# A change to a kernel

A Trainium2 kernel in raw Bass. Each change is traced through the code before it is run; then its result is given, and at the end why.

## The inputs

From the reference program:

~~~python
kernel_name = 'mk_seq_postln_d1_jaxref_r4_f06ab0'
_drawn_inputs = setup_inputs
def setup_inputs(seed: int=0):
    np.random.seed(seed)
    _w = jnp.asarray
    def _L0_attn_setup():
        import jax, jax.numpy as jnp
        import numpy as np
        D_MODEL = 256
        D_STATE = 128
        BATCH = 16
        SEQ = 512
        LN_EPS = 1e-05
        key = jax.random.key(seed)
        ks = jax.random.split(key, 4)
        x = jax.random.normal(ks[0], (BATCH, SEQ, D_MODEL), dtype=jnp.float32)
        A = jax.random.normal(ks[1], (D_STATE, D_STATE), dtype=jnp.float32) * 0.01
        B = jax.random.normal(ks[2], (D_STATE, D_MODEL), dtype=jnp.float32) * 0.01
        C = jax.random.normal(ks[3], (D_MODEL, D_STATE), dtype=jnp.float32) * 0.01
        D = jnp.ones((D_MODEL,), dtype=jnp.float32)
        gamma = jnp.ones((D_MODEL,), dtype=jnp.float32)
        beta = jnp.zeros((D_MODEL,), dtype=jnp.float32)
        return {'x': x, 'A': A, 'B': B, 'C': C, 'D': D, 'gamma': gamma, 'beta': beta}
    _L0_attn_in = _L0_attn_setup()
    def _L0_ffn_setup():
        import jax, jax.numpy as jnp
        import numpy as np
        B, S, H = (2, 1024, 256)
        I = 128
        E = 8
        TOPK = 2
        NGROUP = 2
        TOPK_GROUP = 1
        ROUTED_SCALE = 1.0
        def _silu(x):
            return x * jax.nn.sigmoid(x)
        key = jax.random.key(seed)
        ks = jax.random.split(key, 9)
        def w(k, shape, s=0.05):
            return jax.random.normal(k, shape, dtype=jnp.float32) * s
        return {'hidden_states': jax.random.normal(ks[0], (B, S, H), dtype=jnp.float32), 'router_weight': w(ks[1], (E, H)), 'correction_bias': w(ks[2], (E,)), 'w_gate': w(ks[3], (E, H, I)), 'w_up': w(ks[4], (E, H, I)), 'w_down': w(ks[5], (E, I, H)), 'sw_gate': w(ks[6], (H, I)), 'sw_up': w(ks[7], (H, I)), 'sw_down': w(ks[8], (I, H))}
    _L0_ffn_in = _L0_ffn_setup()
    _d = {'L0_attn_x': _L0_attn_in['x'], 'L0_attn_A': _L0_attn_in['A'], 'L0_attn_B': _L0_attn_in['B'], 'L0_attn_C': _L0_attn_in['C'], 'L0_attn_D': _L0_attn_in['D'], 'L0_attn_gamma': _L0_attn_in['gamma'], 'L0_attn_beta': _L0_attn_in['beta'], 'L0_ffn_router_weight': _L0_ffn_in['router_weight'], 'L0_ffn_correction_bias': _L0_ffn_in['correction_bias'], 'L0_ffn_w_gate': _L0_ffn_in['w_gate'], 'L0_ffn_w_up': _L0_ffn_in['w_up'], 'L0_ffn_w_down': _L0_ffn_in['w_down'], 'L0_ffn_sw_gate': _L0_ffn_in['sw_gate'], 'L0_ffn_sw_up': _L0_ffn_in['sw_up'], 'L0_ffn_sw_down': _L0_ffn_in['sw_down']}
    _x0 = _d['L0_attn_x']
    _d['L0_attn_x'] = jax.random.normal(jax.random.fold_in(jax.random.key(seed), 1), (2, 2048, 256), dtype=_x0.dtype)
    del _x0
    return _d
def setup_inputs(seed=0):
    import zlib
    import numpy as np
    out = dict(_drawn_inputs(seed))
    spreads = {'L0_attn_D': (1.0, 0.2), 'L0_attn_gamma': (1.0, 0.2), 'L0_attn_beta': (0.0, 0.1)}
    factors = {'L0_attn_A': 8.0, 'L0_attn_B': 6.224, 'L0_attn_C': 5.965}
    for name, (base, spread) in spreads.items():
        noise = np.random.default_rng([zlib.crc32(name.encode()), seed]).standard_normal(out[name].shape)
        drawn = base * np.exp(spread * noise) if base else spread * noise
        out[name] = jnp.asarray(drawn.astype(out[name].dtype))
    for name, factor in factors.items():
        out[name] = (out[name] * factor).astype(out[name].dtype)
    return out
~~~

## The kernel

This version passes the check below. Parts that the changes do not touch are left out, as marked.

~~~python
from contextlib import ExitStack
import concourse.bass as bass
from concourse import mybir
ALU = mybir.AluOpType
ACT = mybir.ActivationFunctionType
F32 = mybir.dt.float32
F16 = mybir.dt.float16
I32 = mybir.dt.int32
AX_X = mybir.AxisListType.X
RMAX = bass.bass_isa.ReduceOp.max
P = 128
LN_EPS = 1e-5
MET = 2.0 ** -20
def ssm_moe_kernel(nc, x, A, B, C, D, gamma, beta, router_weight, correction_bias,
                   w_gate, w_up, w_down, sw_gate, sw_up, sw_down, out):
    NB, S, DM = x.shape
    NS = A.shape[0]
    E, _, I = w_gate.shape
    KT = DM // P
    L = NB * S // P
    NCH = P // NB
    WARM = 4
    T4 = 4
    G = L // T4
    GT = T4 * P
    E1 = E + 1
    EPG = E // 2
    assert NS == P and I == P and DM == 2 * P and L % (2 * T4) == 0
    XS = 2.0 ** 11
    WTOP = 14
    CS = 2.0 ** 14
    with ExitStack() as ctx:
        def sb(name, shape, dt=F32):
            return ctx.enter_context(nc.sbuf_tensor(name, shape, dt))
        def sem(name):
            return ctx.enter_context(nc.semaphore(name))
        xres = sb("xres", [P, L, DM])
        xskip = sb("xskip", [P, L, DM])
        xT = sb("xT", [P, KT, L, P])
        states = sb("states", [P, L, P])
# ... lines 41 to 47 left out
        ident = sb("ident", [P, P])
# ... lines 49 to 53 left out
        AT = sb("AT", [P, NS])
        BT = sb("BT", [P, KT, NS])
        CT = sb("CT", [P, KT, P])
        rwT = sb("rwT", [P, KT, E])
        rw16 = sb("rw16", [P, 2, KT, E], F16)
# ... lines 59 to 65 left out
        wg16 = sb("wg16", [P, 2, E1, KT, I], F16)
        wu16 = sb("wu16", [P, 2, E1, KT, I], F16)
# ... lines 68 to 78 left out
        gstates = late[:, 6 * GT:7 * GT].rearrange("p (t c) -> p t c", t=T4)
        x2 = wg[:, :, :, :].rearrange("p e k i -> p (e k i)")[:, 0:2 * T4 * DM].rearrange("p (a t d) -> p a t d", a=2, t=T4)
# ... lines 81 to 87 left out
        x2T = sb("x2T", [P, 2, 2, KT, GT], F16)
# ... lines 89 to 91 left out
        more, both = sb("more", [P, T4, E // 2]), sb("both", [P, T4, E // 2])
# ... lines 93 to 98 left out
        combT = sb("combT", [2 * E, GT], F16)
        pick = sb("pick", [2 * E, E, P], F16)
        bank = [ctx.enter_context(nc.psum_tensor(f"bank{i}", [P, 512], F32)) for i in range(8)]
        ps_scan = bank[0:2]
        ps_xT, ps_mats = bank[2:6], bank[6:8]
        ps_g, ps_u, ps_y = bank[0:2], bank[2:4], bank[4:6]
        ps_comb, ps_misc = bank[6], bank[7]
        ps_misc16 = ps_misc[:, :].bitcast(F16)
        x_in = [sem(f"x_in{i}") for i in range(L // T4)]
        AB_in, Cr_in, vecs_in = sem("AB_in"), sem("Cr_in"), sem("vecs_in")
        w_in = [sem(f"w_in{i}") for i in range(3)]
        const_step, consts = sem("const_step"), sem("consts")
        AB_turned, AB_done, Cr_turned, Cr_done = sem("AB_turned"), sem("AB_done"), sem("Cr_turned"), sem("Cr_done")
        xT_turned, xT_done = sem("xT_turned"), sem("xT_done")
        seed_clear, scan_mm, scan_tanh = sem("seed_clear"), sem("scan_mm"), sem("scan_tanh")
        met_step, met_part, met_all, met_known = sem("met_step"), sem("met_part"), sem("met_all"), sem("met_known")
        fb_mm, fb_tanh, fb_kept = sem("fb_mm"), sem("fb_tanh"), sem("fb_kept")
        runs_done = sem("runs_done")
        skip_done, res_done = sem("skip_done"), sem("res_done")
        wmax_part, wmax_known, wstep, weights_ready = sem("wmax_part"), sem("wmax_known"), sem("wstep"), sem("weights_ready")
        w_high = [sem(f"w_high{i}") for i in range(4)]
        def ahead_sems(prefix):
            names = ("c_done y1_done st1_done mv1_done scaled1 z1_done st2_done mv2_done x2_ready "
                     "rstd1_ready rstd2_ready x2_turned x2_high x2_low logits_done th_done choice_step").split()
            return {name: sem(prefix + name) for name in names}
        main, again = ahead_sems(""), ahead_sems("again_")
        again_up, again_rstd_step = sem("again_up"), sem("again_rstd_step")
        gstates_ready, rstd_step, rstd3_ready = sem("gstates_ready"), sem("rstd_step"), sem("rstd3_ready")
        route_step, comb_turned, combT_ready = sem("route_step"), sem("comb_turned"), sem("combT_ready")
        up_done, silu_done, gu_done, cb_done, h_done, h_high, h_low, down_done = (
            sem("up_done"), sem("silu_done"), sem("gu_done"), sem("cb_done"), sem("h_done"),
            sem("h_high"), sem("h_low"), sem("down_done"))
# ... lines 131 to 135 left out
        pairs = [c * T4 // 2 + j for c in chunks for j in range(T4 // 2)]
        WEIGHT_LOADS = [
# ... lines 138 to 140 left out
             sw_up.rearrange("(k p) i -> p k i", p=P), wu[:, 0, :, :]),
            (w_down.rearrange("e i d -> i e d"), wd[:, 1:E1, :], sw_down, wd[:, 0, :])]
        NVEC = 4
        PE_AT = {5: 0, 7: 1, 19: 5, 22: 6, 26: 7}
        ACT_AT = {20: 6, 23: 7, 27: 8}
        CHOICE_STEPS, STEPS = 8, 10
        block = ctx.enter_context(nc.Block())
        @block.sync
        def _(sp):
            def load_x(n):
                c = chunks[n]
                sp.dma_start(xres[:, c * T4:(c + 1) * T4, :], x_dram[:, c * T4:(c + 1) * T4, :]).then_inc(x_in[c], 16)
# ... lines 153 to 172 left out
            def send(g):
                sp.wait_ge(out_ready, (g + 1) * T4)
                sp.dma_start(out_dram[:, bass.ds(g * T4, T4), :], xskip[:, bass.ds(g * T4, T4), :]).then_inc(out_sent, 16)
# ... lines 176 to 179 left out
        def _(pe):
# ... lines 181 to 186 left out
            def turn_Cr():
                pe.wait_ge(Cr_in, 16 * 2)
                for k in range(KT):
                    pe.transpose(ps_mats[1][:, k * P:(k + 1) * P], C_sb[:, k, :], ident[:, :])
                for k in range(KT):
                    last = pe.transpose(ps_mats[1][:, KT * P + k * E:KT * P + (k + 1) * E], rw_sb[:, k * P:(k + 1) * P],
                                        ident[0:E, 0:E])
                last.then_inc(Cr_turned, 1)
            def turn_x(n):
                pair = pairs[n]
                pe.wait_ge(x_in[pair * 2 // T4], 16)
                if n >= 4:
                    pe.wait_ge(xT_done, n - 3)
                for k in range(KT):
                    for j in range(2):
                        last = pe.transpose(ps_xT[n % 4][:, (k * 2 + j) * P:(k * 2 + j + 1) * P],
                                            xres[:, pair * 2 + j, k * P:(k + 1) * P], ident[:, :])
                last.then_inc(xT_turned, 1)
            def drive(s, tile):
                for k in range(KT):
                    pe.matmul(ps_scan[s % 2][:, 0:P], BT[:, k, :], xT[:, k, tile, :], start=(k == 0), stop=False)
            def scan_step(s, tiles, before):
                if s:
                    pe.wait_ge(scan_tanh, s)
                pe.matmul(ps_scan[s % 2][:, 0:P], AT[:, :], before, start=False, stop=True).then_inc(scan_mm, 1)
                if s + 1 < len(tiles):
                    drive(s + 1, tiles[s + 1])
            turn_x(0)
            turn_x(1)
            pe.wait_ge(AB_done, 1)
            pe.wait_ge(seed_clear, 2)
            seeds = seed[:, :, :].rearrange("p b c -> p (b c)")
            tiles = list(range(L - WARM, L)) + 2 * list(range(L))
            turned = 2
            pe.wait_ge(xT_done, 1)
            drive(0, tiles[0])
            for s in range(WARM + L):
                tile = tiles[s]
                if s + 1 < WARM:
                    pe.wait_ge(xT_done, 1 + (s + 1) // 2)
                elif tile % 2 == 1 and tiles[s + 1] < L - WARM:
                    pe.wait_ge(xT_done, 3 + tiles[s + 1] // 2)
                scan_step(s, tiles, seeds if s in (0, WARM) else run_state[:, (s - 1) % 2, :])
                if s < 2 or (tile % 2 == 1 and turned < len(pairs)):
                    turn_x(turned)
                    turned += 1
                elif s == 2:
                    turn_Cr()
            def piece(e, g, par, sems):
                if e in (0, 1):
                    if e == 0:
                        if not isinstance(g, int) or g:
                            pe.wait_ge(combT_ready, g)
                        else:
                            pe.wait_ge(Cr_done, 2)
                    else:
                        pe.wait_ge(sems["y1_done"], g * 2 + 1)
                    if not isinstance(g, int) or g:
                        pe.wait_ge(gstates_ready, g)
                        src = gstates
                    else:
                        src = states
                    for j in range(2):
                        last = pe.matmul(ps_misc[:, j * DM:(j + 1) * DM], src[:, 2 * e + j, :],
                                         CT[:, :, :].rearrange("p k d -> p (k d)"), start=True, stop=True)
                        last.then_inc(sems["c_done"], 1)
                elif e in (5, 6):
                    half = e - 5
                    if half == 0:
                        pe.wait_ge(sems["x2_ready"], (g + 1) * T4)
                    else:
                        pe.wait_ge(sems["x2_low"], g * 2 + 1)
                    for k in range(KT):
                        for j in range(2):
                            last = pe.transpose(ps_misc[:, (k * 2 + j) * P:(k * 2 + j + 1) * P],
                                                x2[:, par, 2 * half + j, k * P:(k + 1) * P], ident[:, :])
                    last.then_inc(sems["x2_turned"], 1)
                elif e == 7:
                    pe.wait_ge(sems["x2_low"], g * 2 + 2)
                    for t in range(T4):
                        n = 0
                        for px, pw in ((0, 0), (0, 1), (1, 0)):
                            for k in range(KT):
                                last = pe.matmul(ps_misc[:, t * E:(t + 1) * E], x2T[:, par, px, k, t * P:(t + 1) * P],
                                                 rw16[:, pw, k, :], start=(n == 0), stop=(n == 3 * KT - 1))
                                n += 1
                    last.then_inc(sems["logits_done"], 1)
            def up_products(e, par, b):
                for ps, w in ((ps_g[b], wg16), (ps_u[b], wu16)):
                    m = 0
                    for k in range(KT):
                        for pw, px in ((0, 0), (0, 1), (1, 0)):
                            last = pe.matmul(ps[:, :], w[:, pw, e, k, :], x2T[:, par, px, k, :],
                                             start=(m == 0), stop=(m == 3 * KT - 1))
                            m += 1
                return last
            def up(g, e, par, b):
                n = g * E1 + e
                if not isinstance(n, int) or n >= 2:
                    pe.wait_ge(gu_done, n - 1)
                if e == 0:
                    pe.wait_ge(main["x2_low"], g * 2 + 2)
                up_products(e, par, b).then_inc(up_done, 1)
            for i in range(L):
                s = WARM + L + i
                scan_step(s, tiles, seeds if i == 0 else states[:, i - 1, :])
                if i in PE_AT:
                    piece(PE_AT[i], 0, 0, main)
            pe.wait_ge(weights_ready, 4)
            pe.wait_ge(scan_tanh, len(tiles))
            up(0, 0, 0, 0)
            pe.wait_ge(met_known, 1)
            runs_met = pe.value_load(met[0:1, 0:1], min_val=0, max_val=1)
            with pe.If(runs_met == 0):
                with pe.Fori(0, NCH) as c:
                    with pe.Fori(0, L // 2) as l:
                        for j in range(2):
# ... lines 304 to 308 left out
                            pe.matmul(ps_scan[j][:, 0:NB], AT[:, :], fb_state[:, 1 - j, :],
                                      start=False, stop=True).then_inc(fb_mm, 1)
                pe.wait_ge(fb_kept, NCH * L)
                for e in range(E1):
                    piece(e, 0, 0, again)
                up_products(0, 0, 0).then_inc(again_up, 1)
            pe.sem_inc(runs_done, 1)
            def turn_comb(g):
                pe.wait_ge(route_step, (g + 1) * STEPS)
                for t in range(T4):
                    last = pe.transpose(ps_misc16[0:2 * E, t * P:(t + 1) * P],
                                        comb[:, t, :, :].rearrange("p a e -> p (a e)"), ident16[:, :])
                last.then_inc(comb_turned, 1)
            def spread_comb(g, e):
                if e == 1:
                    pe.wait_ge(combT_ready, g + 1)
                if e > 1 or not isinstance(g, int) or g:
                    pe.wait_ge(h_done, g * E + (e - 1))
                pe.matmul(ps_comb[:, :], pick[:, e - 1, :], combT[:, :], start=True, stop=True).then_inc(cb_done, 1)
            def down(g, e):
                pe.wait_ge(h_low, g * E1 + (e + 1))
                if e == 0 and (not isinstance(g, int) or g):
                    pe.wait_ge(z2_done, 2 * g)
                for t in range(T4):
                    for m, (ph, pw) in enumerate(((0, 0), (0, 1), (1, 0))):
                        last = pe.matmul(ps_y[t // 2][:, (t % 2) * DM:(t % 2 + 1) * DM],
                                         h16[:, e % 3, ph, t * P:(t + 1) * P], wd16[:, pw, e, :],
                                         start=(e == 0 and t % 2 == 0 and m == 0),
                                         stop=(e == E1 - 1 and m == 2), skip_group_check=True)
                last.then_inc(down_done, 1)
            def group(g, par, first=False, final=False):
                for e in range(E1):
                    b = (par + e) % 2
                    if e:
                        spread_comb(g, e)
                    if e < E1 - 1:
                        up(g, e + 1, par, 1 - b)
                    elif not final:
                        up(g + 1, 0, 1 - par, 1 - b)
                    if e:
                        down(g, e - 1)
                    else:
                        turn_comb(g)
                        if not first:
                            down(g - 1, E1 - 1)
                    if not final:
                        piece(e, g + 1, 1 - par, main)
            pe.sem_inc(runs_done, 1)
            group(0, 0, first=True)
            group(1, 1)
            with pe.Fori(1, G // 2 - 1) as two:
# ... lines 360 to 365 left out
        def _(act):
            def piece(e, g, par, sems):
                if e in (6, 7):
                    half = e - 6
                    act.wait_ge(sems["x2_turned"], g * 2 + half + 1)
                    nc.scalar.activation(
                        x2T[:, par, 0, :, half * 2 * P:(half + 1) * 2 * P],
                        ps_misc[:, :].rearrange("p (k t) -> p k t", k=KT), ACT.Copy, scale=XS).then_inc(sems["x2_high"], 1)
                elif e == 8:
                    act.wait_ge(sems["logits_done"], g + 1)
                    if not isinstance(g, int) or g:
                        act.wait_ge(sems["choice_step"], g * CHOICE_STEPS)
                    nc.scalar.activation(th[:, :, :], ps_misc[:, 0:T4 * E].rearrange("p (t e) -> p t e", t=T4),
                                         ACT.Tanh, scale=l_un[:, 0:1]).then_inc(sems["th_done"], 1)
            act.wait_ge(seed_clear, 1)
            nc.scalar.activation(act_warm[:, :], seed[:, 0, 0:1], ACT.Silu)
            def step(s, dst):
                act.wait_ge(scan_mm, s + 1)
                nc.scalar.activation(dst, ps_scan[s % 2][:, 0:P], ACT.Tanh).then_inc(scan_tanh, 1)
            for s in range(WARM + L):
                if s in (WARM - 1, WARM + L - 1):
                    act.wait_ge(scan_mm, s + 1)
                    nc.scalar.activation(seed[:, :, 1:NCH],
                                         ps_scan[s % 2][:, 0:P].rearrange("p (b c) -> p b c", b=NB)[:, :, 0:NCH - 1],
                                         ACT.Tanh).then_inc(scan_tanh, 1)
                else:
                    step(s, run_state[:, s % 2, :])
            for i in range(L):
                step(WARM + L + i, states[:, i, :])
                if i in ACT_AT:
                    piece(ACT_AT[i], 0, 0, main)
            act.wait_ge(met_known, 1)
            runs_met = act.value_load(met[0:1, 0:1], min_val=0, max_val=1)
            with act.If(runs_met == 0):
                act.sem_inc(fb_tanh, 1)
                with act.Fori(0, NCH) as c:
                    with act.Fori(0, L // 2) as l:
                        for j in range(2):
                            act.wait_ge(fb_mm, c * L + l * 2 + (j + 1))
                            nc.scalar.activation(states[:, l * 2 + j, :].rearrange("p (b c) -> p c b", b=NB)[:, c, :],
                                                 ps_scan[j][:, 0:NB], ACT.Tanh).then_inc(fb_kept, 1)
                            nc.scalar.activation(fb_state[:, j, :], ps_scan[j][:, 0:NB], ACT.Tanh).then_inc(fb_tanh, 1)
                for e in range(E1):
                    piece(e, 0, 0, again)
                act.wait_ge(again_up, 1)
            def silu(g, e, b):
                n = g * E1 + e
                act.wait_ge(up_done, n + 1)
                if not isinstance(n, int) or n >= 2:
                    act.wait_ge(gu_done, n - 1)
                nc.scalar.activation(sg[:, b, :], ps_g[b][:, :], ACT.Silu, scale=g_un[:, 0:1]).then_inc(silu_done, 1)
            def high(g, e, b):
                n = g * E1 + e
# ... lines 419 to 425 left out
            def group(g, par, final=False):
                for e in range(E1):
                    silu(g, e, (par + e) % 2)
                    if e == E1 - 1 and not final:
                        piece(e, g + 1, 1 - par, main)
                    if e == 0:
                        act.wait_ge(comb_turned, g + 1)
                        if not isinstance(g, int) or g:
                            act.wait_ge(cb_done, g * E)
                        nc.scalar.activation(combT[:, :], ps_misc16[0:2 * E, 0:GT], ACT.Copy).then_inc(combT_ready, 1)
                    high(g, e, (par + e) % 2)
                    if e < E1 - 1 and not final:
                        piece(e, g + 1, 1 - par, main)
# ... lines 439 to 446 left out
        def _(dve):
# ... lines 448 to 452 left out
            UN = 2.0 ** -WTOP / XS
            HS = 2.0 ** 15 / (DM * DM * 4)
            WEIGHTS = [
# ... lines 456 to 459 left out
            def greatest(i):
                nc.vector.tensor_reduce(wmax[:, i:i + 1], WEIGHTS[i][1], AX_X, ALU.max,
                                        apply_absolute_value=True).then_inc(wmax_part, 1)
            def scales():
                dve.wait_ge(wmax_known, 1)
                nc.vector.tensor_scalar(wpow[:, :], wmax_all[:, :], 2.0 ** -60, None, ALU.max).then_inc(wstep, 1)
                dve.wait_ge(wstep, 1)
                nc.vector.tensor_scalar(wpow[:, :].bitcast(I32), wpow[:, :].bitcast(I32), 0x7F800000, None,
                                        ALU.bitwise_and).then_inc(wstep, 1)
                dve.wait_ge(wstep, 2)
                nc.vector.tensor_scalar(wscale[:, :].bitcast(I32), wpow[:, :].bitcast(I32), -1.0,
                                        float((2 * 127 + WTOP) << 23), ALU.mult, ALU.add).then_inc(wstep, 1)
                nc.vector.tensor_scalar(g_un[:, :], wpow[:, 0:1], UN, None, ALU.mult).then_inc(wstep, 1)
                nc.vector.tensor_scalar(l_un[:, :], wpow[:, 2:3], 0.5 * UN, None, ALU.mult).then_inc(wstep, 1)
                nc.vector.tensor_scalar(y_un[:, 1:2], wpow[:, 3:4], wpow[:, 0:1], 2.0 ** -WTOP / HS, ALU.mult, ALU.mult).then_inc(wstep, 1)
                dve.wait_ge(wstep, 6)
                nc.vector.tensor_scalar(u_un[:, 0:1], wscale[:, 0:1], 2.0 ** -WTOP * UN * HS, None, ALU.mult).then_inc(wstep, 1)
                nc.vector.tensor_scalar(u_un[:, 1:2], wscale[:, 0:1], 2.0 ** -WTOP * UN * HS / CS, None, ALU.mult).then_inc(wstep, 1)
                nc.vector.tensor_scalar(y_un[:, 0:1], y_un[:, 1:2], wpow[:, 1:2], None, ALU.mult).then_inc(wstep, 1)
                dve.wait_ge(wstep, 9)
            def split(i):
                _, flat, parts = WEIGHTS[i]
                nc.vector.tensor_scalar(parts[:, 0, :], flat, wscale[:, i:i + 1], None, ALU.mult).then_inc(w_high[i], 1)
                dve.wait_ge(w_high[i], 1)
                nc.vector.scalar_tensor_tensor(parts[:, 1, :], flat, wscale[:, i:i + 1], parts[:, 0, :],
                                               ALU.mult, ALU.subtract).then_inc(weights_ready, 1)
            def between(n):
                if n == 3:
                    dve.wait_ge(Cr_turned, 1)
                    nc.vector.tensor_copy(rwT[:, :, :].rearrange("p k n -> p (k n)"),
                                          ps_mats[1][:, KT * P:KT * P + KT * E]).then_inc(Cr_done, 1)
                    nc.vector.tensor_copy(CT[:, :, :].rearrange("p k n -> p (k n)"),
                                          ps_mats[1][:, 0:KT * P]).then_inc(Cr_done, 1)
                    dve.wait_ge(Cr_done, 1)
                    greatest(2)
                elif n in (5, 7, 9):
                    i = (n - 5) // 2
                    dve.wait_ge(w_in[i], 16 * 2)
                    greatest((0, 1, 3)[i])
                elif n == 11:
                    scales()
                    split(2)
                elif n == 13:
                    split(0)
            for n, pair in enumerate(pairs):
                dve.wait_ge(xT_turned, n + 1)
                nc.vector.tensor_copy(xT[:, :, pair * 2:pair * 2 + 2, :].rearrange("p k j c -> p k (j c)"),
                                      ps_xT[n % 4][:, :].rearrange("p (k j) -> p k j", k=KT)).then_inc(xT_done, 1)
                between(n)
            split(1)
            split(3)
            def stats(k, g, src, st_sem, mv_sem, t0, t1):
                for t in range(t0, t1):
                    nc.vector.bn_stats(st[:, k, t, :], src(t)).then_inc(st_sem, 1)
                dve.wait_ge(st_sem, g * T4 + t1)
                nc.vector.memset(carrier[:, :], 0.0)
                for t in range(t0, t1):
                    nc.vector.bn_aggr(mv[:, k, t, :], st[:, k, t, :]).then_inc(mv_sem, 1)
            def piece(e, g, par, sems):
                if e in (1, 2):
                    e -= 1
                    dve.wait_ge(sems["c_done"], g * T4 + 2 * (e + 1))
                    nc.vector.tensor_tensor(y1[:, 2 * e:2 * e + 2, :], ps_misc[:, :].rearrange("p (j d) -> p j d", j=2),
                                            xskip[:, bass.ds(g * T4 + 2 * e, 2), :], ALU.add).then_inc(sems["y1_done"], 1)
                    dve.wait_ge(sems["y1_done"], g * 2 + (e + 1))
                    stats(0, g, lambda t: y1[:, t, :], sems["st1_done"], sems["mv1_done"], 2 * e, 2 * e + 2)
                elif e == 3:
                    dve.wait_ge(sems["mv1_done"], (g + 1) * T4)
                    for t in range(T4):
                        nc.vector.scalar_tensor_tensor(y1[:, t, :], y1[:, t, :], mv[:, 0, t, 0:1], gamma_bc[:, :],
                                                       ALU.subtract, ALU.mult).then_inc(sems["scaled1"], 1)
                    dve.wait_ge(sems["rstd1_ready"], g + 1)
                    for t in range(T4):
                        dve.wait_ge(sems["scaled1"], g * T4 + (t + 1))
                        nc.vector.scalar_tensor_tensor(y1[:, t, :], y1[:, t, :], rstd[:, 0, 1, t:t + 1],
                                                       xres[:, g * T4 + t, :], ALU.mult, ALU.add).then_inc(sems["z1_done"], 1)
                elif e == 4:
                    dve.wait_ge(sems["z1_done"], (g + 1) * T4)
                    stats(1, g, lambda t: y1[:, t, :], sems["st2_done"], sems["mv2_done"], 0, T4)
                elif e == 5:
                    dve.wait_ge(sems["rstd2_ready"], g + 1)
                    dve.wait_ge(sems["mv2_done"], (g + 1) * T4)
                    for t in range(T4):
                        nc.vector.tensor_scalar(x2[:, par, t, :], y1[:, t, :], mv[:, 1, t, 0:1],
                                                rstd[:, 1, 1, t:t + 1], ALU.subtract, ALU.mult).then_inc(sems["x2_ready"], 1)
                elif e in (6, 7):
                    half = e - 6
                    dve.wait_ge(sems["x2_high"], g * 2 + half + 1)
                    nc.vector.scalar_tensor_tensor(
                        x2T[:, par, 1, :, half * 2 * P:(half + 1) * 2 * P],
                        ps_misc[:, :].rearrange("p (k t) -> p k t", k=KT), XS,
                        x2T[:, par, 0, :, half * 2 * P:(half + 1) * 2 * P], ALU.mult, ALU.subtract).then_inc(sems["x2_low"], 1)
# ... lines 552 to 554 left out
                def then(ins):
                    nonlocal done
                    done += 1
                    ins.then_inc(sems["choice_step"], 1)
                    dve.wait_ge(sems["choice_step"], g * CHOICE_STEPS + done)
# ... lines 560 to 579 left out
            def weigh(g):
                done = 0
                def then(ins):
                    nonlocal done
                    done += 1
                    ins.then_inc(route_step, 1)
                    dve.wait_ge(route_step, g * STEPS + done)
                then(tt(level[:, :, :, :], level[:, :, :, :], lower[:, :, :].unsqueeze(1).to_broadcast([P, T4, E, E]), ALU.mult))
                then(tt(ahead[:, :, :, :], ahead[:, :, :, :], level[:, :, :, :], ALU.add))
                then(nc.vector.tensor_reduce(rank[:, :, :], ahead[:, :, :, :], AX_X, ALU.add))
                flat = [v[:, :, :].rearrange("p t e -> p (t e)") for v in (kept, rank, score)]
                then(nc.vector.scalar_tensor_tensor(flat[0], flat[1], 2.0, flat[2], ALU.is_lt, ALU.mult))
                then(nc.vector.tensor_reduce(total[:, :, 0], kept[:, :, :], AX_X, ALU.add))
                then(ts(total[:, :, 1], total[:, :, 0], 1e-20, 1.0 / CS, ALU.add, ALU.mult))
                then(nc.vector.reciprocal(total[:, :, 0], total[:, :, 1]))
                then(tt(kept[:, :, :], kept[:, :, :], total[:, :, 0:1].to_broadcast([P, T4, E]), ALU.mult))
                if not isinstance(g, int) or g:
                    dve.wait_ge(comb_turned, g)
                then(nc.vector.tensor_copy(comb[:, :, 0, :], kept[:, :, :]))
                then(tt(comb[:, :, 1, :], kept[:, :, :], comb[:, :, 0, :], ALU.subtract))
                assert done == STEPS, done
            dve.wait_ge(res_done, L // T4)
            dve.wait_ge(weights_ready, 4)
            for e in range(E1):
                piece(e, 0, 0, main)
            choose(0, main)
            dve.wait_ge(scan_tanh, WARM + 2 * L)
            nc.vector.tensor_tensor(met_diff[:, :, :],
                                    states[:, L - 1, :].rearrange("p (b c) -> p b c", b=NB)[:, :, 0:NCH - 1],
# ... lines 609 to 650 left out
            def group(g, par, first=False, final=False):
                for e in range(E1):
                    inner(g, e, (par + e) % 2)
                    if e in (1, 2, 3) and not first:
                        close(e - 1, g - 1, 1 - par)
                    if not final:
                        piece(e, g + 1, 1 - par, main)
                        if e == E1 - 1:
                            choose(g + 1, main)
                            weigh(g + 1)
            weigh(0)
            group(0, 0, first=True)
            group(1, 1)
            with dve.Fori(1, G // 2 - 1) as two:
                group(two * 2, 0)
# ... lines 666 to 672 left out
        def _(pool):
# ... lines 674 to 695 left out
            def skip(n):
                c = chunks[n]
                pool.wait_ge(x_in[c], 16)
                nc.gpsimd.tensor_tensor(xskip[:, c * T4:(c + 1) * T4, :], xres[:, c * T4:(c + 1) * T4, :],
                                        D_bc[:, :].unsqueeze(1).to_broadcast([P, T4, DM]), ALU.mult).then_inc(skip_done, 1)
            def residual(n):
                c = chunks[n]
                pool.wait_ge(skip_done, n + 1)
                pool.wait_ge(xT_turned, T4 // 2 * (n + 1))
                nc.gpsimd.tensor_tensor(xres[:, c * T4:(c + 1) * T4, :], xres[:, c * T4:(c + 1) * T4, :],
                                        beta_bc[:, :].unsqueeze(1).to_broadcast([P, T4, DM]), ALU.add).then_inc(res_done, 1)
            for n in range(L // T4):
                skip(n)
                if n == 4:
                    pool.wait_ge(wmax_part, 4)
                    nc.gpsimd.partition_all_reduce(wmax_all[:, :], wmax[:, :], P, RMAX).then_inc(wmax_known, 1)
                residual(n)
# ... lines 713 to 730 left out
            def low(g, e, b):
                pool.wait_ge(h_high, g * E1 + (e + 1))
                nc.gpsimd.tensor_tensor(h16[:, e % 3, 1, :], h[:, b, :], h16[:, e % 3, 0, :], ALU.subtract).then_inc(h_low, 1)
            pool.wait_ge(runs_done, 1)
            def group(g, par, first=False, final=False):
                count = g * 3 + (2 if first else 1)
                if not final:
                    copy_states(g + 1)
                for e in range(E1):
                    low(g, e, (par + e) % 2)
                    if e == 2 and not first:
                        rsqrt(2, g - 1, mv3_done, rstd_step, rstd3_ready, count)
                    if e == 2 and not final:
                        rsqrt(0, g + 1, main["mv1_done"], rstd_step, main["rstd1_ready"], count + (0 if first else 1))
                    elif e == 4 and not final:
                        rsqrt(1, g + 1, main["mv2_done"], rstd_step, main["rstd2_ready"], count + (1 if first else 2))
# ... lines 747 to 754 left out
_INS = ["L0_attn_x", "L0_attn_A", "L0_attn_B", "L0_attn_C", "L0_attn_D", "L0_attn_gamma", "L0_attn_beta",
        "L0_ffn_router_weight", "L0_ffn_correction_bias", "L0_ffn_w_gate", "L0_ffn_w_up", "L0_ffn_w_down",
        "L0_ffn_sw_gate", "L0_ffn_sw_up", "L0_ffn_sw_down"]
def kernel(**inputs):
# ... lines 759 to 763 left out
    for name in _INS:
        a = np.ascontiguousarray(inputs[name])
        arrays[f"in_{name}_dram"] = a
        args.append(nc.dram_tensor(f"in_{name}_dram", a.shape, mybir.dt.from_np(a.dtype), kind="ExternalInput").ap())
    shape = inputs["L0_attn_x"].shape
    args.append(nc.dram_tensor("out_0_dram", shape, F32, kind="ExternalOutput").ap())
# ... lines 770 to 773 left out
~~~

## The check

Each version is built for the chip and then run in the instruction-level simulator with its race detector on. The run must end, and the outputs must be finite and agree with the reference within bounds. A version can fail by a data race, a semaphore race, a deadlock, NaN or inf, wrong values, a read of memory that it has not written, or a refusal by the build. The simulator fills memory that was never written with NaN and refuses most reads of bytes that still belong to an earlier tile.

## Change 1, to the kernel above

~~~diff
--- before.py
+++ after.py
@@ -99,8 +99,8 @@
         combT = sb("combT", [2 * E, GT], F16)
         pick = sb("pick", [2 * E, E, P], F16)
         bank = [ctx.enter_context(nc.psum_tensor(f"bank{i}", [P, 512], F32)) for i in range(8)]
-        ps_scan = bank[0:2]
-        ps_xT, ps_mats = bank[2:6], bank[6:8]
+        ps_scan = bank[4:6]
+        ps_xT, ps_mats = bank[0:4], bank[6:8]
         ps_g, ps_u, ps_y = bank[0:2], bank[2:4], bank[4:6]
         ps_comb, ps_misc = bank[6], bank[7]
         ps_misc16 = ps_misc[:, :].bitcast(F16)
@@ -109,7 +109,7 @@
         w_in = [sem(f"w_in{i}") for i in range(3)]
         const_step, consts = sem("const_step"), sem("consts")
         AB_turned, AB_done, Cr_turned, Cr_done = sem("AB_turned"), sem("AB_done"), sem("Cr_turned"), sem("Cr_done")
-        xT_turned, xT_done = sem("xT_turned"), sem("xT_done")
+        xT_turned, xT_first, xT_done = sem("xT_turned"), sem("xT_first"), sem("xT_done")
         seed_clear, scan_mm, scan_tanh = sem("seed_clear"), sem("scan_mm"), sem("scan_tanh")
         met_step, met_part, met_all, met_known = sem("met_step"), sem("met_part"), sem("met_all"), sem("met_known")
         fb_mm, fb_tanh, fb_kept = sem("fb_mm"), sem("fb_tanh"), sem("fb_kept")
@@ -141,8 +141,13 @@
              sw_up.rearrange("(k p) i -> p k i", p=P), wu[:, 0, :, :]),
             (w_down.rearrange("e i d -> i e d"), wd[:, 1:E1, :], sw_down, wd[:, 0, :])]
         NVEC = 4
-        PE_AT = {5: 0, 7: 1, 19: 5, 22: 6, 26: 7}
-        ACT_AT = {20: 6, 23: 7, 27: 8}
+        FIRST = 2
+        HALVES = 2 * (len(pairs) - FIRST)
+        PE_AT = {2: (0, 0), 3: (0, 1), 6: (1, 0), 7: (1, 1), 18: (5, 0), 19: (5, 1), 21: (6, 0), 22: (6, 1),
+                 26: (7, 0), 27: (7, 1)}
+        ACT_AT = {20: 6, 23: 7, 28: 8}
+        UP_FROM = 28
+        NUP = 2 * 3 * KT
         CHOICE_STEPS, STEPS = 8, 10
         block = ctx.enter_context(nc.Block())
         @block.sync
@@ -192,15 +197,12 @@
                     last = pe.transpose(ps_mats[1][:, KT * P + k * E:KT * P + (k + 1) * E], rw_sb[:, k * P:(k + 1) * P],
                                         ident[0:E, 0:E])
                 last.then_inc(Cr_turned, 1)
-            def turn_x(n):
+            def turn_x(n, k):
                 pair = pairs[n]
                 pe.wait_ge(x_in[pair * 2 // T4], 16)
-                if n >= 4:
-                    pe.wait_ge(xT_done, n - 3)
-                for k in range(KT):
-                    for j in range(2):
-                        last = pe.transpose(ps_xT[n % 4][:, (k * 2 + j) * P:(k * 2 + j + 1) * P],
-                                            xres[:, pair * 2 + j, k * P:(k + 1) * P], ident[:, :])
+                for j in range(2):
+                    last = pe.transpose(ps_xT[n % 4][:, (k * 2 + j) * P:(k * 2 + j + 1) * P],
+                                        xres[:, pair * 2 + j, k * P:(k + 1) * P], ident[:, :])
                 last.then_inc(xT_turned, 1)
             def drive(s, tile):
                 for k in range(KT):
@@ -211,74 +213,69 @@
                 pe.matmul(ps_scan[s % 2][:, 0:P], AT[:, :], before, start=False, stop=True).then_inc(scan_mm, 1)
                 if s + 1 < len(tiles):
                     drive(s + 1, tiles[s + 1])
-            turn_x(0)
-            turn_x(1)
+            for n in range(FIRST):
+                for k in range(KT):
+                    turn_x(n, k)
             pe.wait_ge(AB_done, 1)
             pe.wait_ge(seed_clear, 2)
             seeds = seed[:, :, :].rearrange("p b c -> p (b c)")
             tiles = list(range(L - WARM, L)) + 2 * list(range(L))
-            turned = 2
-            pe.wait_ge(xT_done, 1)
+            pe.wait_ge(xT_first, 1)
             drive(0, tiles[0])
             for s in range(WARM + L):
-                tile = tiles[s]
-                if s + 1 < WARM:
-                    pe.wait_ge(xT_done, 1 + (s + 1) // 2)
-                elif tile % 2 == 1 and tiles[s + 1] < L - WARM:
-                    pe.wait_ge(xT_done, 3 + tiles[s + 1] // 2)
+                nxt = s + 1 if s + 1 < WARM else WARM + tiles[s + 1]
+                if nxt % 2 == 0 and nxt < 2 * FIRST:
+                    pe.wait_ge(xT_first, nxt // 2 + 1)
+                elif nxt % 2 == 0 and s + 1 < L:
+                    pe.wait_ge(xT_done, nxt - 2 * FIRST + 2)
                 scan_step(s, tiles, seeds if s in (0, WARM) else run_state[:, (s - 1) % 2, :])
-                if s < 2 or (tile % 2 == 1 and turned < len(pairs)):
-                    turn_x(turned)
-                    turned += 1
-                elif s == 2:
+                if s < HALVES:
+                    turn_x(FIRST + s // 2, s % 2)
+                elif s == HALVES:
                     turn_Cr()
-            def piece(e, g, par, sems):
-                if e in (0, 1):
-                    if e == 0:
+            def piece(e, g, par, sems, halves=(0, 1)):
+                for half in halves:
+                    if e in (0, 1):
+                        if half == 0 and e == 1:
+                            pe.wait_ge(sems["y1_done"], g * 2 + 1)
+                        elif half == 0 and (not isinstance(g, int) or g):
+                            pe.wait_ge(combT_ready, g)
+                        elif half == 0:
+                            pe.wait_ge(Cr_done, 2)
                         if not isinstance(g, int) or g:
-                            pe.wait_ge(combT_ready, g)
+                            pe.wait_ge(gstates_ready, g)
+                            src = gstates
                         else:
-                            pe.wait_ge(Cr_done, 2)
-                    else:
-                        pe.wait_ge(sems["y1_done"], g * 2 + 1)
-                    if not isinstance(g, int) or g:
-                        pe.wait_ge(gstates_ready, g)
-                        src = gstates
-                    else:
-                        src = states
-                    for j in range(2):
-                        last = pe.matmul(ps_misc[:, j * DM:(j + 1) * DM], src[:, 2 * e + j, :],
-                                         CT[:, :, :].rearrange("p k d -> p (k d)"), start=True, stop=True)
-                        last.then_inc(sems["c_done"], 1)
-                elif e in (5, 6):
-                    half = e - 5
-                    if half == 0:
-                        pe.wait_ge(sems["x2_ready"], (g + 1) * T4)
-                    else:
-                        pe.wait_ge(sems["x2_low"], g * 2 + 1)
-                    for k in range(KT):
+                            src = states
+                        pe.matmul(ps_misc[:, half * DM:(half + 1) * DM], src[:, 2 * e + half, :],
+                                  CT[:, :, :].rearrange("p k d -> p (k d)"), start=True, stop=True).then_inc(sems["c_done"], 1)
+                    elif e in (5, 6):
+                        if half == 0 and e == 5:
+                            pe.wait_ge(sems["x2_ready"], (g + 1) * T4)
+                        elif half == 0:
+                            pe.wait_ge(sems["x2_low"], g * 2 + 1)
                         for j in range(2):
-                            last = pe.transpose(ps_misc[:, (k * 2 + j) * P:(k * 2 + j + 1) * P],
-                                                x2[:, par, 2 * half + j, k * P:(k + 1) * P], ident[:, :])
-                    last.then_inc(sems["x2_turned"], 1)
-                elif e == 7:
-                    pe.wait_ge(sems["x2_low"], g * 2 + 2)
-                    for t in range(T4):
-                        n = 0
-                        for px, pw in ((0, 0), (0, 1), (1, 0)):
-                            for k in range(KT):
-                                last = pe.matmul(ps_misc[:, t * E:(t + 1) * E], x2T[:, par, px, k, t * P:(t + 1) * P],
-                                                 rw16[:, pw, k, :], start=(n == 0), stop=(n == 3 * KT - 1))
-                                n += 1
-                    last.then_inc(sems["logits_done"], 1)
-            def up_products(e, par, b):
-                for ps, w in ((ps_g[b], wg16), (ps_u[b], wu16)):
-                    m = 0
-                    for k in range(KT):
-                        for pw, px in ((0, 0), (0, 1), (1, 0)):
-                            last = pe.matmul(ps[:, :], w[:, pw, e, k, :], x2T[:, par, px, k, :],
-                                             start=(m == 0), stop=(m == 3 * KT - 1))
-                            m += 1
+                            pe.transpose(ps_misc[:, (half * 2 + j) * P:(half * 2 + j + 1) * P],
+                                         x2[:, par, 2 * (e - 5) + j, half * P:(half + 1) * P],
+                                         ident[:, :]).then_inc(sems["x2_turned"], 1)
+                    elif e == 7:
+                        if half == 0:
+                            pe.wait_ge(sems["x2_low"], g * 2 + 2)
+                        for t in (2 * half, 2 * half + 1):
+                            n = 0
+                            for px, pw in ((0, 0), (0, 1), (1, 0)):
+                                for k in range(KT):
+                                    last = pe.matmul(ps_misc[:, t * E:(t + 1) * E], x2T[:, par, px, k, t * P:(t + 1) * P],
+                                                     rw16[:, pw, k, :], start=(n == 0), stop=(n == 3 * KT - 1))
+                                    n += 1
+                            last.then_inc(sems["logits_done"], 1)
+            def up_products(e, par, b, of=range(NUP)):
+                for n in of:
+                    ps, w = ((ps_g[b], wg16), (ps_u[b], wu16))[n // (NUP // 2)]
+                    m = n % (NUP // 2)
+                    pw, px = ((0, 0), (0, 1), (1, 0))[m % 3]
+                    last = pe.matmul(ps[:, :], w[:, pw, e, m // 3, :], x2T[:, par, px, m // 3, :],
+                                     start=(m == 0), stop=(m == NUP // 2 - 1))
                 return last
             def up(g, e, par, b):
                 n = g * E1 + e
@@ -287,14 +284,20 @@
                 if e == 0:
                     pe.wait_ge(main["x2_low"], g * 2 + 2)
                 up_products(e, par, b).then_inc(up_done, 1)
+            n_up = 0
             for i in range(L):
                 s = WARM + L + i
                 scan_step(s, tiles, seeds if i == 0 else states[:, i - 1, :])
                 if i in PE_AT:
-                    piece(PE_AT[i], 0, 0, main)
-            pe.wait_ge(weights_ready, 4)
-            pe.wait_ge(scan_tanh, len(tiles))
-            up(0, 0, 0, 0)
+                    e, half = PE_AT[i]
+                    piece(e, 0, 0, main, halves=(half,))
+                if i == UP_FROM:
+                    pe.wait_ge(weights_ready, 4)
+                if i >= UP_FROM:
+                    up_products(0, 0, 0, of=(n_up, n_up + 1))
+                    n_up += 2
+            up_products(0, 0, 0, of=range(n_up, NUP)).then_inc(up_done, 1)
+            up(0, 1, 0, 1)
             pe.wait_ge(met_known, 1)
             runs_met = pe.value_load(met[0:1, 0:1], min_val=0, max_val=1)
             with pe.If(runs_met == 0):
@@ -311,7 +314,8 @@
                 pe.wait_ge(fb_kept, NCH * L)
                 for e in range(E1):
                     piece(e, 0, 0, again)
-                up_products(0, 0, 0).then_inc(again_up, 1)
+                for e in range(2):
+                    up_products(e, 0, e).then_inc(again_up, 1)
             pe.sem_inc(runs_done, 1)
             def turn_comb(g):
                 pe.wait_ge(route_step, (g + 1) * STEPS)
@@ -342,7 +346,8 @@
                     if e:
                         spread_comb(g, e)
                     if e < E1 - 1:
-                        up(g, e + 1, par, 1 - b)
+                        if e or not first:
+                            up(g, e + 1, par, 1 - b)
                     elif not final:
                         up(g + 1, 0, 1 - par, 1 - b)
                     if e:
@@ -353,7 +358,6 @@
                             down(g - 1, E1 - 1)
                     if not final:
                         piece(e, g + 1, 1 - par, main)
-            pe.sem_inc(runs_done, 1)
             group(0, 0, first=True)
             group(1, 1)
             with pe.Fori(1, G // 2 - 1) as two:
@@ -367,12 +371,12 @@
             def piece(e, g, par, sems):
                 if e in (6, 7):
                     half = e - 6
-                    act.wait_ge(sems["x2_turned"], g * 2 + half + 1)
+                    act.wait_ge(sems["x2_turned"], g * 8 + 4 * (half + 1))
                     nc.scalar.activation(
                         x2T[:, par, 0, :, half * 2 * P:(half + 1) * 2 * P],
                         ps_misc[:, :].rearrange("p (k t) -> p k t", k=KT), ACT.Copy, scale=XS).then_inc(sems["x2_high"], 1)
                 elif e == 8:
-                    act.wait_ge(sems["logits_done"], g + 1)
+                    act.wait_ge(sems["logits_done"], (g + 1) * T4)
                     if not isinstance(g, int) or g:
                         act.wait_ge(sems["choice_step"], g * CHOICE_STEPS)
                     nc.scalar.activation(th[:, :, :], ps_misc[:, 0:T4 * E].rearrange("p (t e) -> p t e", t=T4),
@@ -390,6 +394,11 @@
                                          ACT.Tanh).then_inc(scan_tanh, 1)
                 else:
                     step(s, run_state[:, s % 2, :])
+                if 1 <= s <= HALVES:
+                    n, k = FIRST + (s - 1) // 2, (s - 1) % 2
+                    act.wait_ge(xT_turned, 2 * FIRST + s)
+                    nc.scalar.activation(xT[:, k, pairs[n] * 2:pairs[n] * 2 + 2, :].rearrange("p j c -> p (j c)"),
+                                         ps_xT[n % 4][:, k * 2 * P:(k + 1) * 2 * P], ACT.Copy).then_inc(xT_done, 1)
             for i in range(L):
                 step(WARM + L + i, states[:, i, :])
                 if i in ACT_AT:
@@ -407,7 +416,7 @@
                             nc.scalar.activation(fb_state[:, j, :], ps_scan[j][:, 0:NB], ACT.Tanh).then_inc(fb_tanh, 1)
                 for e in range(E1):
                     piece(e, 0, 0, again)
-                act.wait_ge(again_up, 1)
+                act.wait_ge(again_up, 2)
             def silu(g, e, b):
                 n = g * E1 + e
                 act.wait_ge(up_done, n + 1)
@@ -483,31 +492,24 @@
                 dve.wait_ge(w_high[i], 1)
                 nc.vector.scalar_tensor_tensor(parts[:, 1, :], flat, wscale[:, i:i + 1], parts[:, 0, :],
                                                ALU.mult, ALU.subtract).then_inc(weights_ready, 1)
-            def between(n):
-                if n == 3:
-                    dve.wait_ge(Cr_turned, 1)
-                    nc.vector.tensor_copy(rwT[:, :, :].rearrange("p k n -> p (k n)"),
-                                          ps_mats[1][:, KT * P:KT * P + KT * E]).then_inc(Cr_done, 1)
-                    nc.vector.tensor_copy(CT[:, :, :].rearrange("p k n -> p (k n)"),
-                                          ps_mats[1][:, 0:KT * P]).then_inc(Cr_done, 1)
-                    dve.wait_ge(Cr_done, 1)
-                    greatest(2)
-                elif n in (5, 7, 9):
-                    i = (n - 5) // 2
-                    dve.wait_ge(w_in[i], 16 * 2)
-                    greatest((0, 1, 3)[i])
-                elif n == 11:
-                    scales()
-                    split(2)
-                elif n == 13:
-                    split(0)
-            for n, pair in enumerate(pairs):
-                dve.wait_ge(xT_turned, n + 1)
+            for n in range(FIRST):
+                pair = pairs[n]
+                dve.wait_ge(xT_turned, 2 * (n + 1))
                 nc.vector.tensor_copy(xT[:, :, pair * 2:pair * 2 + 2, :].rearrange("p k j c -> p k (j c)"),
-                                      ps_xT[n % 4][:, :].rearrange("p (k j) -> p k j", k=KT)).then_inc(xT_done, 1)
-                between(n)
-            split(1)
-            split(3)
+                                      ps_xT[n][:, :].rearrange("p (k j) -> p k j", k=KT)).then_inc(xT_first, 1)
+            for i in (0, 1, 3):
+                dve.wait_ge(w_in[min(i, 2)], 16 * 2)
+                greatest(i)
+            dve.wait_ge(Cr_turned, 1)
+            nc.vector.tensor_copy(rwT[:, :, :].rearrange("p k n -> p (k n)"),
+                                  ps_mats[1][:, KT * P:KT * P + KT * E]).then_inc(Cr_done, 1)
+            nc.vector.tensor_copy(CT[:, :, :].rearrange("p k n -> p (k n)"),
+                                  ps_mats[1][:, 0:KT * P]).then_inc(Cr_done, 1)
+            dve.wait_ge(Cr_done, 1)
+            greatest(2)
+            scales()
+            for i in (0, 1, 3, 2):
+                split(i)
             def stats(k, g, src, st_sem, mv_sem, t0, t1):
                 for t in range(t0, t1):
                     nc.vector.bn_stats(st[:, k, t, :], src(t)).then_inc(st_sem, 1)
@@ -598,7 +600,7 @@
                 then(nc.vector.tensor_copy(comb[:, :, 0, :], kept[:, :, :]))
                 then(tt(comb[:, :, 1, :], kept[:, :, :], comb[:, :, 0, :], ALU.subtract))
                 assert done == STEPS, done
-            dve.wait_ge(res_done, L // T4)
+            dve.wait_ge(res_done, 2)
             dve.wait_ge(weights_ready, 4)
             for e in range(E1):
                 piece(e, 0, 0, main)
@@ -659,6 +661,7 @@
                             choose(g + 1, main)
                             weigh(g + 1)
             weigh(0)
+            dve.wait_ge(res_done, L // T4)
             group(0, 0, first=True)
             group(1, 1)
             with dve.Fori(1, G // 2 - 1) as two:
@@ -701,12 +704,12 @@
             def residual(n):
                 c = chunks[n]
                 pool.wait_ge(skip_done, n + 1)
-                pool.wait_ge(xT_turned, T4 // 2 * (n + 1))
+                pool.wait_ge(xT_turned, T4 * (n + 1))
                 nc.gpsimd.tensor_tensor(xres[:, c * T4:(c + 1) * T4, :], xres[:, c * T4:(c + 1) * T4, :],
                                         beta_bc[:, :].unsqueeze(1).to_broadcast([P, T4, DM]), ALU.add).then_inc(res_done, 1)
             for n in range(L // T4):
                 skip(n)
-                if n == 4:
+                if n == 3:
                     pool.wait_ge(wmax_part, 4)
                     nc.gpsimd.partition_all_reduce(wmax_all[:, :], wmax[:, :], P, RMAX).then_inc(wmax_known, 1)
                 residual(n)
~~~

### Trace

**Step 1, hunks.**
- Banks: `ps_scan` moves to 4,5 and `ps_xT` to 0..3. `ps_mats` stays on 6,7.
- New semaphore `xT_first`.
- `FIRST = 2`, `HALVES`, half-piece tables, `UP_FROM`, `NUP`.
- PE `turn_x(n, k)` does one half and loses its `xT_done` wait. The start and scan waits are rewritten.
- PE `piece` is split into halves. `x2_turned` and `logits_done` increment more often.
- `up_products` is sliced, `up(0, 1)` is hoisted, and the `scan_tanh` wait before `up` goes.
- `again_up` rises to 2, and one `runs_done` increment goes.
- ACT has new waits on `x2_turned` and `logits_done`, plus new copies `ps_xT` -> `xT`.
- DVE: `between` goes, and the weight work becomes straight code. `res_done` is 2 first, all later.
- Pool: the residual wait is `T4 * (n + 1)`, and the all-reduce is at n == 3.

**Step 2, sizes.** L = 32, G = 8, NCH = 64, 16 pairs, HALVES = 28. The definition of `chunks` is left out. The old waits (`3 + tiles[s + 1] // 2`) and `drive(0, tiles[0])` with tile 28 fit pairs 14, 15, 0, 1, ... 13.

**Step 3, do drives find xT written?**
- s=1: nxt=2, wait `xT_first` 2, tile 30 from pair 15. Good.
- s=3: nxt=4, wait `xT_done` 2, the two halves of tiles 0 and 1. ACT supplies them after its steps 1 and 2.
- s=15: nxt=16, tile 12, wait 14. Pair 6 is n=8, halves 12 and 13, count 14.
- s=29: nxt=30, tile 26, wait 28, the last halves.
- s=31 onward reads tiles already waited for.

ACT gives count s-1 after step s-1, which needs only `scan_mm` = s. PE has issued that before waiting at s. No cycle, and every drive's read is covered by `xT_first`, or by `act.wait_ge(xT_turned, 2 * FIRST + s)` and `xT_done`.

**Step 4, reuse of a ps_xT bank four pairs later.** Half h goes to bank (2 + h//2) % 4. h=4 writes bank 0, read by DVE for n=0, and `xT_first` 1 was waited for. h=6 writes bank 1, and `xT_first` 2 was waited for at s=1. h=8 overwrites bank 2, halves 0 and 1, while PE at s=7 had waited for `xT_done` 6. The removed wait is replaced for reuse by a later pair.

**Step 5, may the second half be written while the first is being read?** Both halves of one pair share a bank. Half 0 is `ps_xT[2][:, 0:256]` and half 1 is `ps_xT[2][:, 256:512]`, both in bank 2, all 128 partitions.

PE at s=0 turns half 0, so `xT_turned` = 5. At s=1 PE waits `scan_tanh` 1 and `xT_first` 2, issues the matmul that makes `scan_mm` 2, drives step 2 and at once runs `turn_x(2, 1)` into bank 2.

ACT at s=1 waits `scan_mm` 2, does its tanh, waits `xT_turned` 5 and reads bank 2, columns 0 to 255. The fifth increment is half 0 alone. PE waits for no `xT_done` until s=3, and its next wait on `scan_tanh` comes at s=2, after this transpose.

So the PE write of half 1 and the ACT read of half 0 have no order either way. A middle trip, s=15: PE writes half 15 (n=9, bank 1, k=1), while ACT after step 15 waits `xT_turned` 19, half 14, and reads bank 1. PE had waited only for `xT_done` 14, halves 0 to 13. The last such trip, s=27: half 27 is written in bank 3 (n=15) while half 26 is read there.

At even s the PE moves to the next bank, so those trips are clean. Columns are disjoint, but the Trainium skill's PSUM page says that two engines on one bank and 32-partition quadrant collide even at disjoint columns, a TensorE write against a ScalarE read included, and asks for a semaphore guard by bank. This is an unordered bank conflict, repeated on 14 trips.

**Step 6, half pieces.** Piece 0 at i=2,3 reads states 0 and 1, finished by `pe.wait_ge(scan_tanh, s)`. Piece 1 at i=6,7 reads 2 and 3. DVE waits `c_done` 2 and 4, both halves of each. `x2_turned` rises 4 per piece, 8 per group, and ACT waits for 4 and 8. `logits_done` rises once per t, 4 per group, and ACT waits `(g + 1) * T4`. In bank 7 the reader starts after both halves, unlike in step 5.

**Step 7, order of pieces against ACT.** ACT piece 6 at i=20 needs PE i=19. PE at i=21 waits `x2_low` 1, fed by ACT i=20. ACT i=23 needs PE i=22, PE i=26 needs ACT i=23, and ACT i=28 needs PE i=27. All run forward.

**Step 8, early up products.** i=28..31 issue 8 of 12 and the remainder is 4, so the counter reaches `NUP`. Order of m, k and flags is as before. `x2_low` 2 was waited for by piece 7. Banks 0 and 2 have no reader left: `xT_done` 28 closes the copies. `up(0, 1)` takes banks 1 and 3, also free. `group(0)` skips it, so `up_done` counts match.

Does dropping the wait on `scan_tanh` expose bank 5 to `down`? DVE's `scan_tanh` wait of `WARM + 2 * L` leads towards `met_known`, whose lines are left out. `down` also waits for `h_low`, behind a SiLU queued after the last tanh. Closed.

**Step 9, fallback and runs_done.** `again_up` gets two increments and ACT waits for 2. Banks 4 and 5 hold no up product. The printed waiter asks `runs_done` 1. Other waiters may lie in left-out lines.

**Step 10, DVE and Pool.** `greatest` takes `w_in` 0, 1, 2 for i = 0, 1, 3. `Cr_turned` comes at PE s=28, which needs no late DVE work. Pool at n=3 waits for four maxima, and residuals 0..2 need `xT_turned` 4, 8, 12. `res_done` 2 covers chunk 0, used by group 0, and the full wait precedes `group(0, 0, first=True)`, whose pieces read group 1. `T4 * (n + 1)` matches four halves a chunk. No cycle.

**Step 11, weighing.** Counts, values and progress hold. The remaining fault is step 5: from s=1 a PE transpose and an ACT copy use one bank with no semaphore between them. The missing order is certain. Whether it is reported depends on the detector judging by bank, since the bytes are disjoint. The forecast is a PSUM bank conflict, reported as a race.

Verdict before the run: it fails with a data race (chance of passing: 36 in 100).

### Result

The version failed with a data race.

~~~text
PsumBankConflict: PSUM bank conflict (core 0): Activation READ(bank2) and the earlier PE WRITE(bank2) both use PSUM bank 2, partitions 0-31, and nothing orders them: the earlier instruction is PE instruction #23 and engine Activation is only synchronized with PE instructions through #19.
Prior Instruction I-133 :  PE Matmult out=[dt.float32@bank2_set+384:[[512, 128], [1, 128]]] in=[dt.float32@ident_set:[[128, 128], [1, 128]], dt.float32@xres_set+384:[[8192, 128], [1, 128]]] start_tensor_calc=True stop_tensor_calc=True is_transpose=True tile_size=(128, 128) tile_position=(0, 0)  update:S[xT_turned]++1
Current Instruction I-2578 : ACT Activation wait:S[xT_turned]>=5 out=[dt.float32@xT_set:[[8192, 128], [1, 256]]] in=[dt.float32@bank2_set:[[512, 128], [1, 256]], 0, 1, 0] func=ActivationFunctionType.Copy  update:S[xT_done]++1
~~~

## Trying a fix

Step 5 found this: the PE WRITE(bank2) at column 384 belongs to half 1, and the Activation READ(bank2) waits only for xT_turned>=5, half 0. A repair must separate the halves; alternating banks does so without making the scan wait for each copy.

~~~diff
--- before.py
+++ after.py
@@ -144,4 +144,6 @@
         FIRST = 2
         HALVES = 2 * (len(pairs) - FIRST)
+        def xT_bank(n, k):
+            return ps_xT[n if n < FIRST else (FIRST + 2 * (n - FIRST) + k) % 4]
         PE_AT = {2: (0, 0), 3: (0, 1), 6: (1, 0), 7: (1, 1), 18: (5, 0), 19: (5, 1), 21: (6, 0), 22: (6, 1),
                  26: (7, 0), 27: (7, 1)}
@@ -202,5 +204,5 @@
                 pe.wait_ge(x_in[pair * 2 // T4], 16)
                 for j in range(2):
-                    last = pe.transpose(ps_xT[n % 4][:, (k * 2 + j) * P:(k * 2 + j + 1) * P],
+                    last = pe.transpose(xT_bank(n, k)[:, (k * 2 + j) * P:(k * 2 + j + 1) * P],
                                         xres[:, pair * 2 + j, k * P:(k + 1) * P], ident[:, :])
                 last.then_inc(xT_turned, 1)
@@ -399,5 +401,5 @@
                     act.wait_ge(xT_turned, 2 * FIRST + s)
                     nc.scalar.activation(xT[:, k, pairs[n] * 2:pairs[n] * 2 + 2, :].rearrange("p j c -> p (j c)"),
-                                         ps_xT[n % 4][:, k * 2 * P:(k + 1) * 2 * P], ACT.Copy).then_inc(xT_done, 1)
+                                         xT_bank(n, k)[:, k * 2 * P:(k + 1) * 2 * P], ACT.Copy).then_inc(xT_done, 1)
             for i in range(L):
                 step(WARM + L + i, states[:, i, :])
~~~

Half h now uses bank (2 + h) % 4, so reuse comes after four halves. For h >= 4 the latest xT_done wait covers at least halves 0 to h - 3, including h - 4; halves 2 and 3 follow xT_first 2. The first two pairs keep their layout. The tighter reuse distance is covered, and xT_done 28 still precedes the up products. A hidden fault in omitted weight, met or Pool lines is the main risk; passing is likely. Chance of passing: 84 in 100.

The patched version passed the check.

The run bears out, in the simulator, that alternating banks removes the conflict: the write of the next half and the copy of the half before it may still overlap, but now in different banks. The patched version was not run on a chip. The patch cures the fault and keeps the half-pair turns and their overlap with the scan, giving up no part of the change. A PE wait on `xT_done` before each second half would also close it, but gives up that overlap. The `xT_bank` lines passed together, and no run tested one alone.

## Why change 1 failed

The rule is the Trainium skill's, from its PSUM page: guard by bank and quadrant, not by address. Before the change, `xT_turned` rose once per whole pair and DVE read only after that, while `pe.wait_ge(xT_done, n - 3)` held back the reuse of the bank. A chip could be harmed too when the accesses overlap: the page measured a TensorE write against a ScalarE read as `PSUM_COLLISION`, with wrong data read (this kernel: not run).

The trace in hindsight. The forecast was right, and step 5 decided it. Recounting gives odd s from 1 to 27, so 14 trips, and banks 2, 1 and 3 at s = 1, 15 and 27, as written. The result settles step 11's doubt whether the detector judges by bank. The pass of the patched version supports, in the simulator, the waits and counts of steps 3 and 6 to 10, whose lines it keeps; step 4's bank reuse gives way to a shorter cycle, which the same waits cover. Step 8 leaned partly on left-out lines (`met_known`), and step 9 left other waiters of `runs_done` open; the pass supports its `again_up` count only if the run entered the fallback, which is not shown.

To carry over. When a change splits one PSUM fill into parts signalled separately, check whether a later part lands in the same bank and quadrant while another engine reads the earlier part; disjoint columns do not help.
